# A change to a kernel

A Trainium2 kernel in raw Bass. Each change is traced through the code before it is run; then its result is given, and at the end why.

## The inputs

From the reference program:

~~~python
kernel_name = 'mk_prb_d2_jaxref_r8_b79b87'
~~~

The reference program's inputs, by name, type and shape:

~~~text
L0_attn_x: float32 [2, 2048, 256]
L0_attn_norm1_w: float32 [256]
L0_attn_wq: float32 [256, 128]
L0_attn_wk: float32 [256, 128]
L0_attn_wv: float32 [256, 256]
L0_attn_gk_w1: float32 [256, 16]
L0_attn_gk_w2: float32 [16, 128]
L0_attn_gk_b: float32 [128]
L0_attn_wg: float32 [256, 256]
L0_attn_gnorm_w: float32 [32]
L0_attn_wo: float32 [256, 256]
L0_attn_ffn_norm_w: float32 [256]
L0_attn_w_gate: float32 [256, 704]
L0_attn_w_up: float32 [256, 704]
L0_attn_w_down: float32 [704, 256]
L0_ffn_gate_w: float32 [14, 256]
L0_ffn_cls_w: float32 [14, 256]
L0_ffn_extra_scale: float32 [14]
L0_ffn_extra_bias: float32 [14]
L0_ffn_wg: float32 [14, 176, 256]
L0_ffn_wu: float32 [14, 176, 256]
L0_ffn_wd: float32 [14, 256, 176]
L0_ffn_sg: float32 [352, 256]
L0_ffn_su: float32 [352, 256]
L0_ffn_sd: float32 [256, 352]
L1_attn_norm_w: float32 [256]
L1_attn_in_proj_w: float32 [6448, 256]
L1_attn_conv_w: float32 [3072, 4]
L1_attn_conv_b: float32 [3072]
L1_attn_dt_bias: float32 [48]
L1_attn_A_log: float32 [48]
L1_attn_D_param: float32 [48]
L1_attn_inner_norm_w: float32 [3072]
L1_attn_out_proj_w: float32 [256, 3072]
L1_attn_conv_state: float32 [1, 3072, 3]
L1_attn_ssm_state: float32 [1, 48, 128, 64]
L1_ffn_router_w: float32 [256, 16]
L1_ffn_gate_w: float32 [16, 256, 96]
L1_ffn_up_w: float32 [16, 256, 96]
L1_ffn_down_w: float32 [16, 96, 256]
~~~

## The kernel

This version passes the check below. Parts that the changes do not touch are left out, as marked.

~~~python
from contextlib import ExitStack
import concourse.bass as bass
from concourse import mybir
F32 = mybir.dt.float32
F32R = mybir.dt.float32r
U32 = mybir.dt.uint32
I32 = mybir.dt.int32
ACT = mybir.ActivationFunctionType
ALU = mybir.AluOpType
AX = mybir.AxisListType
P = 128
B, T, D = 2, 2048, 256
KD = D // P
TS = 512
NS = T // TS
NJ = TS // P
# ... lines 17 to 24 left out
HM, PH, NST = 48, 64, 128
# ... lines 26 to 35 left out
XW = D + XTRA
FIRST_ROW = max(NB, B * NB1) * P
OUT_ROWS = FIRST_ROW + 2 * B * T
_cols = {}
# ... lines 40 to 45 left out
    _cols[_n] = (_at, _at + _w)
# ... lines 47 to 67 left out
def rsqrt(act, ph, out, x, eps, name):
    act.activation(out, x, ACT.Ln, bias=eps).then_inc(ph[name + "_ln"], 1)
    need(act, ph, **{name + "_ln": 1})
    act.activation(out, out, ACT.Exp, scale=-0.5).then_inc(ph[name], 1)
def program(nc, xT, table, gla_w, gla_wo, wbc, moe0, ffn0, moe1, mamba, a_dram, outT):
    ctx = ExitStack()
    with ctx:
        pool = [ctx.enter_context(nc.semaphore(f"sig{i}")) for i in range(118)]
        assert [s.num for s in pool] == list(range(pool[0].num, pool[0].num + len(pool)))
        def sb(name, shape, dt=F32, where=ctx):
            return where.enter_context(nc.sbuf_tensor(name, shape, dt))
        bank = ctx.enter_context(nc.psum_tensor("bank", [P, 8, TS], F32))
        tab = sb("tab", [P, TABLE_W])
        def col(name):
            a, b = _cols[name]
            return tab[:, a:b]
        def colk(name, k=KD):
            return col(name).rearrange("p (k c) -> p k c", k=k)
        ident = col("ident")
        swdge = {n: ctx.enter_context(nc.semaphore(n)) for n in
                 [f"group{r}" for r in range(4)] + [f"put{r}" for r in range(4)] + [f"home{a}{r}" for a in range(2) for r in range(4)] +
                 ["vec", "weights", "ordered0", "ordered1"] + [f"sent{b}{r}" for b in range(B) for r in range(4)]}
        down_drams = (nc.dram_tensor("down0_scratch", (2, IN0 // 2, E0, D), F32, kind="Internal").ap(),
                      nc.dram_tensor("down1_scratch", (IN1, NE, D), F32, kind="Internal").ap())
# ... lines 92 to 94 left out
        a_drams = (a_dram, nc.dram_tensor("a_scratch1", (HM, T), F32, kind="Internal").ap())
        ea_drams = tuple(nc.dram_tensor(f"ea_scratch{b}", (HM, T), F32, kind="Internal").ap() for b in range(B))
        dec_dram = nc.dram_tensor("dec_scratch", (B * NS * HM * NJ,), F32, kind="Internal").ap()
        f_dram = nc.dram_tensor("f_scratch", (B * NS, 2, P, KD, TS), F32, kind="Internal").ap()
        ffn_dram = nc.dram_tensor("ffn_split", (ffn0.shape[0] + -(-SH0 // P), P, 2 * MLP_W), F32, kind="Internal").ap()
        acc_dram = nc.dram_tensor("acc_scratch", (B, P, KD, T), F32, kind="Internal").ap()
        rows_dram = nc.dram_tensor("rows_scratch", (B * T, D), F32, kind="Internal").ap()
        sorted_dram = nc.dram_tensor("sorted_scratch", (NB * P, XW), F32, kind="Internal").ap()
        out_dram = nc.dram_tensor("expert_scratch", (OUT_ROWS, D), F32, kind="Internal").ap()
        sorted1_dram = nc.dram_tensor("sorted1_scratch", (B * NB1 * P, XW), F32, kind="Internal").ap()
        out1_dram = nc.dram_tensor("expert1_scratch", (OUT_ROWS, D), F32, kind="Internal").ap()
        home = sb("home", [P, B * T // P + 1])
        with ExitStack() as own:
            disp = {n: sb("disp_" + n, shape, dt, own) for n, shape, dt in (
                ("place", [P, 2, B * T // P], U32), ("expert", [P, NB], I32), ("of_block", [P, NB], F32))}
            disp["home"] = home
            layer0(nc, pool, bank, table, tab, vec_dram, xT, gla_w, gla_wo, ffn0, mamba, ffn_dram, wi_dram, wo_dram, acc_dram, moe0, moe1, down_drams, rows_dram,
                   sorted_dram, disp, swdge, col, colk)
            experts(nc, pool, bank, moe0, down_drams[0], sorted_dram, sorted1_dram, out_dram, disp, swdge, col)
        st = {n: sb(n, shape) for n, shape in (
            ("b_tok", [P, B * T // P, NST]),
            ("c_feat", [P, B * T]),
            ("cb", [P, B * T // P, P]),
            ("a_tok", [P, B * T // P, HM]),
            ("w_tok", [P, B * T // P, HM]))}
        with ExitStack() as own:
# ... lines 121 to 127 stand in the diff
def places(dve, p, n0, E, NG, one, pick, comb, ranks, sums, tmp, past, numbers, count, found, base, out):
    def made(n):
        dve.wait_ge(p, n0 + n)
    def eg(a):
        return a.rearrange("p (e g) -> p e g", e=E)
# ... lines 133 to 146 left out
    dve.tensor_tensor(below, upto, total, ALU.subtract).then_inc(p, 1)
    dve.tensor_scalar(parts.unsqueeze(2), eg(upto)[:, :, NG - 1:NG], 1.0 / P, (P - 0.5) / P, ALU.mult, ALU.add).then_inc(p, 1)
    made(8)
    dve.tensor_tensor(eg(sel), parts.unsqueeze(2).broadcast_to([P, E, NG]),
                      numbers[:, 1, 0:NG].unsqueeze(1).broadcast_to([P, E, NG]), ALU.is_ge).then_inc(p, 1)
# ... lines 152 to 156 left out
    dve.tensor_tensor(first, upto_b, blocks, ALU.subtract).then_inc(p, 1)
    for i in range(2):
        dve.tensor_tensor(past[i], numbers[:, 1, i * HB:(i + 1) * HB].unsqueeze(2).broadcast_to([P, HB, E]),
                          upto_b.unsqueeze(1).broadcast_to([P, HB, E]), ALU.is_gt).then_inc(p, 1)
# ... lines 161 to 165 left out
    dve.tensor_tensor(pick, pick, one, ALU.subtract).then_inc(p, 1)
    made(19)
    dve.tensor_scalar(out["expert"], numbers[:, 0], float(E - 1), 0.0, ALU.min, ALU.add).then_inc(p, 1)
    dve.tensor_tensor(ge(pos), ge(pos), starts.unsqueeze(1).broadcast_to([P, NG, E]), ALU.add).then_inc(p, 1)
# ... lines 170 to 186 left out
def own_row(dve, ph, partition, n, spot, home, slot):
    dve.scalar_tensor_tensor(home[:, slot], partition, float(n * P), spot[:, slot], ALU.add, ALU.max).then_inc(ph["home"], 1)
IN_TABLE = "places() counts the experts whose rows have ended, from 0 on, and takes the least of that and the last expert"
def layer0(nc, pool, bank, table, tab, vec_dram, xT, gla_w, gla_wo, ffn0, m_dram, ffn_dram, wi_dram, wo_dram, acc_dram, moe0, moe1, down_drams, rows_dram,
           sorted_dram, disp, swdge, col, colk):
    G = B * NS
# ... lines 193 to 197 left out
    with ExitStack() as own:
        def sb(name, shape, dt=F32):
            return own.enter_context(nc.sbuf_tensor("l0_" + name, shape, dt))
# ... lines 201 to 203 left out
        small = sb("small", [P, 2])
# ... lines 205 to 211 left out
        home = disp["home"]
# ... lines 213 to 216 left out
        ph = Phase(nc, pool)
        with (nc.sbuf_tensor("l0_home", [P, NG + 1], I32) as home_int,
              nc.Block(no_gpsimd_drain=True) as block):
            @block.sync
            def _(sp):
                sp.dma_start(x[:], xT[0, :, :, 0:TS]).then_inc(ph["x"], 16)
                sp.dma_start(tab[:], table).then_inc(ph["table"], 16)
# ... lines 224 to 227 left out
                sp.wait_ge(ph["table"], 16)
            @block.gpsimd
            def _(pl):
                pl.iota(home_int[:, 0:NG], [[2 * P, NG]], base=FIRST_ROW, channel_multiplier=2).then_inc(ph["home"], 1)
                pl.iota(home_int[:, NG:NG + 1], [[0, 1]], base=0, channel_multiplier=1).then_inc(ph["home"], 1)
            @block.vector
            def _(dve):
                dve.memset(state[:], 0.0)
                dve.memset(zeros[:], 0.0)
                dve.wait_ge(ph["home"], 2)
                dve.tensor_copy(home[:], home_int[:]).then_inc(ph["homes"], 1)
# ... lines 239 to 241 left out
                dve.wait_ge(ph["table"], 16)
# ... lines 243 to 254 left out
        g_l, g_m, cum, rest, eb, enb = (sb(n, [P, TS]) for n in ("g_l", "g_m", "cum", "rest", "eb", "enb"))
# ... lines 256 to 274 left out
        ph = Phase(nc, pool)
        ROWS = (slice(0, CH), slice(CH, 2 * CH))
        SPLITS = NT + NCT
        PER = 4
        def done(eng, name, g, per=1):
            if g >= 0:
                eng.wait_ge(ph[name], (g + 1) * per)
# ... lines 282 to 289 left out
        def at(g):
# ... lines 291 to 305 left out
        with nc.Block(no_gpsimd_drain=True) as block:
            @block.sync
            def _(sp):
# ... lines 309 to 341 left out
                def clear(a):
                    n = sorted_dram.shape[0] // G
                    rows = sorted_dram[a * n:(a + 1) * n].rearrange("(r p) d -> p r d", p=P)
                    sp.dma_start(rows, zeros[:].unsqueeze(1).broadcast_to([P, n // P, XW])).then_inc(ph["cleared"], 16)
# ... lines 346 to 360 left out
                def kept_sum(g):
                    bb, ts = at(g)
                    done(sp, "evac", g)
                    sp.dma_start(acc_dram[bb, :, :, ts], base[:, g % 3]).then_inc(ph[f"kept{g % 3}"], 16)
# ... lines 365 to 378 left out
                for k in BEATS:
# ... lines 380 to 388 left out
                    if has(a + 1) and a >= 0:
                        bb, ts = at(a + 1)
                        done(sp, "base", a)
                        sp.dma_start(x[:], xT[bb, :, :, ts]).then_inc(ph["x"], 16)
# ... lines 393 to 413 left out
                bb, ts = at(G - 1)
                done(sp, "evac", G - 1)
                sp.dma_start(acc_dram[bb, :, :, ts], base[:, (G - 1) % 3]).then_inc(ph[f"kept{(G - 1) % 3}"], 16)
# ... lines 417 to 640 left out
            def _(act):
# ... lines 642 to 644 left out
                def turned(c):
# ... lines 646 to 861 left out
            def _(dve):
# ... lines 863 to 919 left out
                    dve.scalar_tensor_tensor(rt["one"][:, :, 0:E0], rt["gate"][:], 1.0, lg[:, :, E0:2 * E0],
                                             ALU.add, ALU.mult).then_inc(ph["gated"], 1)
# ... lines 922 to 1003 left out
                def out_norm(c):
# ... lines 1005 to 1011 left out
                    dve.scalar_tensor_tensor(xo[:], xo[:], small[:, 0:1], sgate[:, c % 2], ALU.mult, ALU.mult).then_inc(ph["og"], 1)
                def out_low(c):
                    done(dve, "og_hi", c)
                    done(dve, "gla_ps", c - 1)
                    dve.tensor_tensor(og_lo[:], xo[:], og_hi[:].bitcast(F32), ALU.subtract).then_inc(ph["og_lo"], 1)
                def keys(a):
# ... lines 1018 to 1024 left out
                    dve.tensor_tensor(kl[:], bank[:, 3, :], rest[:], ALU.mult).then_inc(ph["kl"], 1)
# ... lines 1026 to 1034 left out
                def hidden_low(f, t):
# ... lines 1036 to 1038 left out
                    dve.tensor_tensor(u_lo[:, n % 2], su[:, n % 2], u_hi[:, n % 2].bitcast(F32), ALU.subtract).then_inc(ph["u_lo"], 1)
# ... lines 1040 to 1045 left out
                def attention_weights():
# ... lines 1047 to 1050 left out
                    dve.tensor_tensor(w_lo[:], w_raw, w_hi[:].bitcast(F32), ALU.subtract).then_inc(ph["w_lo"], 1)
                    dve.tensor_tensor(wo_lo[:], wo_raw, wo_hi[:].bitcast(F32), ALU.subtract).then_inc(ph["w_lo"], 1)
                def centre(a):
                    done(dve, "mean", a)
                    dve.tensor_tensor(xc[:], x[:], both(bank[:, 2, :]), ALU.subtract).then_inc(ph["xc"], 1)
# ... lines 1056 to 1061 left out
                for k in BEATS:
# ... lines 1063 to 1103 left out
                    for t in range(2, NT):
                        if has(f):
                            hidden(f, t)
                        if t == 4 and has(f):
                            done(dve, "s_hi", f)
                            dve.tensor_tensor(h_lo[:], xn[:, f % 3], h_hi[:].bitcast(F32), ALU.subtract).then_inc(ph["s_lo"], 1)
# ... lines 1110 to 1131 left out
def experts(nc, pool, bank, moe0, down_dram, sorted_dram, sorted1_dram, out_dram, disp, swdge, col):
# ... lines 1133 to 1135 left out
    with ExitStack() as own:
        def sb(name, shape, dt=F32, where=own):
            return where.enter_context(nc.sbuf_tensor("ex_" + name, shape, dt))
# ... lines 1139 to 1141 left out
        with ExitStack() as setup:
# ... lines 1143 to 1150 left out
            with nc.Block(no_gpsimd_drain=True) as block:
# ... lines 1152 to 1164 left out
                def _(act):
                    for i in range(NI):
                        act.wait_ge(ph[f"raw{i % RG}"], (i // RG + 1) * 16)
                        for k in range(KD):
                            act.activation(columns(gu_hi, i, k), tile_of(i, k), ACT.Copy).then_inc(ph["high"], 1)
                        if i in DOWN_AT:
                            h = DOWN_AT.index(i)
                            act.wait_ge(ph[f"down{h}"], 32)
                            act.activation(wd_hi[:, :, h, :], wd_raw[:, h], ACT.Copy).then_inc(ph["down_high"], 1)
# ... lines 1174 to 1185 left out
        with ExitStack() as blocks:
            RX, RO, RH = 4, 4, 8
# ... lines 1188 to 1190 left out
            spot, home = sb("spot", [P, RH, 1], F32, blocks), sb("home", [P, RH, 1], U32, blocks)
# ... lines 1192 to 1198 left out
            def done(eng, name, n):
                if n >= 0:
                    eng.wait_ge(ph[name], n + 1)
# ... lines 1202 to 1207 left out
            with nc.Block(no_gpsimd_drain=True) as block:
                @block.sync
                def _(sp):
                    for n in range(USED0):
                        done(sp, "xt", n - RX)
                        done(sp, "spot", n - RX)
                        sp.dma_start(x[:, n % RX], sorted_dram[rows(n)]).then_inc(ph[f"x{n % RX}"], 16)
                        if n == RX:
                            sp.wait_ge(ph["zeros"], 1)
                        if n >= RX:
                            m = n - RX
                            for i in range(m * NCLEAR // (USED0 - RX), (m + 1) * NCLEAR // (USED0 - RX)):
                                sp.dma_start(sorted1_dram[rows(i)], zeros[:]).then_inc(ph["cleared"], 16)
# ... lines 1221 to 1284 left out
                def _(act):
# ... lines 1286 to 1299 left out
                    def out(n):
# ... lines 1301 to 1304 left out
                        act.activation(y[:, n % RO], bank[:, OUT + n % 2, 0:D], ACT.Copy, scale=weight[:, n % RH, :]).then_inc(ph["y"], 1)
# ... lines 1306 to 1315 left out
                def _(dve):
                    def low(n):
                        done(dve, "x_hi", n)
                        dve.tensor_tensor(x_lo[:, n % 2].rearrange("p k t -> p (k t)"), bank[:, XT + n % 2, 0:D],
                                          x_hi[:, n % 2].rearrange("p k t -> p (k t)").bitcast(F32), ALU.subtract).then_inc(ph["x_lo"], 1)
# ... lines 1321 to 1325 left out
                    def weigh(n):
                        done(dve, "spot", n)
                        own_row(dve, ph, partition, n, spot, home, n % RH)
# ... lines 1329 to 1337 left out
                    def hidden_low(n):
                        done(dve, "h_hi", n)
                        dve.scalar_tensor_tensor(h_lo[:, n % 2].rearrange("p q t -> p (q t)"), bank[0:HH, HT + n % 2, 0:D], 0.5,
                                                 h_hi[:, n % 2].rearrange("p q t -> p (q t)").bitcast(F32), ALU.mult, ALU.subtract)\
                            .then_inc(ph["h_lo"], 1)
                    dve.memset(zeros[:], 0.0).then_inc(ph["zeros"], 1)
                    for k in BEATS:
                        if has(k + 2):
                            low(k + 2)
                            choice(k + 2)
                        if has(k):
                            gated(k)
                        if has(k - 1):
                            hidden_low(k - 1)
# ... lines 1352 to 1358 stand in the diff
    with ExitStack() as own:
# ... lines 1360 to 1366 stand in the diff
        xc, sq = sb("xc", [P, KD, TS]), sb("sq", [P, KD, TS])
        ln = sb("ln", [P, 2, TS])
        xn = sb("xn", [P, 2, KD, TS])
        hm = sb("hm", [P, KD, TS])
# ... lines 1371 to 1379 stand in the diff
        ph = Phase(nc, pool)
        def done(eng, name, g, per=1):
            if g >= 0:
                eng.wait_ge(ph[name], (g + 1) * per)
        def has(g):
            return 0 <= g < G
        def at(g):
            return g // NS, slice(g % NS * TS, (g % NS + 1) * TS)
        def both(t):
            return t.unsqueeze(1).broadcast_to([P, KD, TS])
        def groups(g):
            return slice(g * NJ, (g + 1) * NJ)
        def wide(t):
            return t.broadcast_to([P, NJ, NE])
# ... lines 1394 to 1397 left out
        with nc.Block(no_gpsimd_drain=True) as block:
            @block.sync
            def _(sp):
                def fetch(g):
                    bb, ts = at(g)
                    if g >= RA:
                        sp.wait_ge(ph[f"kept{g % RA}"], g // RA * 16)
                    sp.dma_start(acc[:, g % RA], acc_dram[bb, :, :, ts]).then_inc(ph[f"acc{g % RA}"], 16)
                def expert_rows(g):
                    done(sp, "turned", g - 2)
                    sp.dma_start(ring[:, g % 2].rearrange("p j c d -> p j (c d)"),
                                 rows_out[FIRST_ROW + 2 * g * TS:FIRST_ROW + 2 * (g + 1) * TS].rearrange("(j p c) d -> p j (c d)", p=P, c=2))\
# ... lines 1410 to 1415 stand in the diff
                    a, b, c = k, k - 1, k - 2
                    if has(a + 1):
                        fetch(a + 1)
                    if a and has(a + 1):
                        expert_rows(a + 1)
                    if has(b):
                        bb, ts = at(b)
                        done(sp, "base", b)
                        sp.dma_start(acc_dram[bb, :, :, ts], acc[:, b % RA]).then_inc(ph[f"kept{b % RA}"], 16)
                        done(sp, "f_lo", b)
                        sp.dma_start(f_dram[b, 0], f_hi[:].bitcast(F32)).then_inc(ph["f_kept"], 16)
                        sp.dma_start(f_dram[b, 1], f_lo[:].bitcast(F32)).then_inc(ph["f_kept"], 16)
# ... lines 1428 to 1439 stand in the diff
            def _(pe):
                def rows_turned(a):
                    done(pe, "x_tok", a - 3)
                    pe.wait_ge(ph[f"in{a % 2}"], (a // 2 + 1) * 16)
                    for j in range(NJ):
                        for k in range(KD):
                            for c in range(2):
                                i = pe.matmul(bank[:, k, j * P:(j + 1) * P], ring[:, a % 2, j, c, k * P:(k + 1) * P], col("ident"),
                                              start=c == 0, stop=c == 1)
                    i.then_inc(ph["turned"], 1)
                def steps(c):
# ... lines 1451 to 1458 stand in the diff
                    done(pe, "tok", c - 2)
                    for j in range(NJ):
                        for k in range(KD):
                            i = pe.matmul(bank[:, 3, j * NE:(j + 1) * NE], xn[:, c % 2, k, j * P:(j + 1) * P],
                                          colk("router1")[:, k, :], start=k == 0, stop=k == KD - 1)
# ... lines 1464 to 1475 left out
                def project(c):
# ... lines 1477 to 1480 left out
                    for m in range(2):
                        for k in range(KD):
                            cs = slice(m * P, m * P + P)
# ... lines 1484 to 1486 left out
                def token_rows(c):
                    done(pe, "acc_sum", min(c + 2, G - 1))
                    for j in range(NJ):
                        for k in range(KD):
                            o = (j % 2) * D + k * P
                            i = pe.transpose(bank[:, j // 2, o:o + P], xn[:, c % 2, k, j * P:(j + 1) * P], col("ident"))
                    i.then_inc(ph["xt"], 1)
                def turn(c):
# ... lines 1495 to 1498 left out
                    for j in range(NJ):
                        i = pe.transpose(bank[:, 7, j * P:(j + 1) * P], b_feat[:, j * P:(j + 1) * P], col("ident"))
                    i.then_inc(ph["bt_ps"], 1)
                def scores(c):
                    done(pe, "c_feat", c)
                    for j in range(NJ):
                        o = c * TS + j * P
                        i = pe.matmul(bank[:, 4, j * P:(j + 1) * P], b_feat[:, j * P:(j + 1) * P],
                                      st["c_feat"][:, o:o + P], start=True, stop=True)
                    i.then_inc(ph["cb_ps"], 1)
                def tokens(c):
                    done(pe, "wend", c)
# ... lines 1511 to 1518 stand in the diff
                    done(pe, "b_tok", (bb + 1) * NS - 1)
                    n = NG * NE
                    pick = pick_all[:, bb * NG:(bb + 1) * NG, :].rearrange("p g e -> p (g e)")
                    pe.matmul(bank[:, 7, 0:n], col("causal128"), pick, start=True, stop=True)
                    pe.matmul(bank[:, 7, n:2 * n], col("mean"), pick, start=True, stop=True).then_inc(ph["ranks"], 1)
                for k in BEATS:
# ... lines 1525 to 1538 left out
                    if has(c):
                        token_rows(c)
                        turn(c)
                        scores(c)
                    if has(a):
# ... lines 1544 to 1555 stand in the diff
                        done(act, "var", b)
                        done(act, "hm", b - 1, KD)
                        done(act, "xn", b - 1)
                        done(act, "small", 0)
                        act.activation(ln[:, 0, :], bank[:, 2, :], ACT.Ln, bias=small[:], scale=1.0 + 1e-5).then_inc(ph["rr_ln"], 1)
                        act.activation(ln[:, 1, :], bank[:, 2, :], ACT.Ln, bias=col("eps5")).then_inc(ph["ln_out"], 1)
                    if has(c):
                        done(act, "u", c)
                        act.activation(lnu, u, ACT.Ln).then_inc(ph["lnu"], 1)
                    if has(b):
                        done(act, "ln_out", b)
                        act.activation(ln[:, 1, :], ln[:, 1, :], ACT.Exp, scale=-0.5).then_inc(ph["rstd"], 1)
                        done(act, "rr_ln", b)
# ... lines 1569 to 1575 stand in the diff
                    if has(c - 1):
                        done(act, "at_ps", c - 1)
                        for m, n in ((0, "a_tok"), (1, "w_tok")):
                            i = act.activation(st[n][:, groups(c - 1), :].rearrange("p j h -> p (j h)"),
                                               bank[:, 3, 64 + m * NJ * HM:64 + (m + 1) * NJ * HM], ACT.Copy)
                        i.then_inc(ph["tok"], 1)
                    if has(c):
                        done(act, "bc_ps", c)
                        act.activation(b_feat[:], bank[:, 4, :], ACT.Copy).then_inc(ph["b_feat"], 1)
                        act.activation(st["c_feat"][:, c * TS:(c + 1) * TS], bank[:, 5, :], ACT.Copy).then_inc(ph["c_feat"], 1)
                    if has(b):
                        done(act, "hm", b, KD)
                        done(act, "bc_ps", b - 1)
                        done(act, "f_kept", b - 1, 32)
                        act.activation(f_hi[:], hm[:], ACT.Copy).then_inc(ph["f_hi"], 1)
# ... lines 1591 to 1594 left out
                    if has(c):
                        done(act, "xt", c)
                        act.activation(x_all[:, groups(c), 0:D].rearrange("p (q j) d -> p q j d", q=2),
                                       bank[:, 0:2, :].rearrange("p q (j d) -> p q j d", j=2), ACT.Copy).then_inc(ph["x_tok"], 1)
                        done(act, "bt_ps", c)
                        act.activation(st["b_tok"][:, groups(c), :].rearrange("p j n -> p (j n)"), bank[:, 7, :], ACT.Copy)\
                            .then_inc(ph["b_tok"], 1)
                        done(act, "a", c)
                        act.activation(ends[:], a_log[:, P - 1::P], ACT.Exp).then_inc(ph["ends"], 1)
                        done(act, "ends", c)
                        act.activation(ru, a_log, ACT.Exp).then_inc(ph["ea"], 1)
                        done(act, "rest", c)
                        act.activation(rest, rest, ACT.Exp).then_inc(ph["wend"], 1)
            @block.gpsimd
            def _(pl):
                for k in BEATS:
# ... lines 1611 to 1615 left out
                    if k in SCATTER:
                        done(pl, "place", 0, PLACE_OPS)
                        done(pl, "x_tok", NS - 1)
                        for n in range(*SCATTER[k]):
                            for i in range(2):
                                m = 2 * n + i
                                if m >= 4:
                                    pl.wait_ge(swdge[f"sent0{m % 4}"], m // 4 * 16)
                                pl.indirect_dma_start(sorted_dram[:], bass.IndirectOffsetOnAxis(ap=disp1["place"][:, i, n:n + 1], axis=0),
# ... lines 1625 to 1631 stand in the diff
                dve.tensor_copy(w_hi[:], w_raw).then_inc(ph["w_hi"], 1)
                done(dve, "w_hi", 0)
                dve.tensor_tensor(w_lo[:], w_raw, w_hi[:].bitcast(F32), ALU.subtract).then_inc(ph["w_lo"], 1)
                for k in BEATS:
                    a, b, c = k, k - 1, k - 2
# ... lines 1637 to 1643 stand in the diff
                        dve.tensor_copy(rt["lg"][:], bank[:, 3, 0:NJ * NE].rearrange("p (j e) -> p j e", j=NJ)).then_inc(ph["lg"], 1)
                        done(dve, "u", c)
                        dve.tensor_scalar_add(d, u, -1.0).then_inc(ph["d"], 1)
                        done(dve, "lg", c)
                        dve.tensor_reduce(rt["m"][:, :, 0:1], rt["lg"][:], AX.X, ALU.max).then_inc(ph["rmax"], 1)
                        done(dve, "d", c)
                        dve.tensor_tensor(corr, ez, d, ALU.subtract).then_inc(ph["c"], 1)
                        done(dve, "rmax", c)
                        dve.tensor_tensor(rt["sh"][:], rt["lg"][:], wide(rt["m"][:, :, 0:1]), ALU.subtract).then_inc(ph["shifted"], 1)
                    if has(a):
                        dve.wait_ge(ph[f"acc{a % RA}"], (a // RA + 1) * 16)
                        done(dve, "turned", a)
                        dve.tensor_tensor(acc[:, a % RA], bank[:, 0:KD, :], acc[:, a % RA], ALU.add).then_inc(ph["acc_sum"], 1)
                    if has(b):
# ... lines 1658 to 1664 left out
                        for i in range(KD):
                            dve.scalar_tensor_tensor(hm[:, i, :], xc[:, i, :], col("norm_m")[:, i:i + 1], ln[:, 0, :],
                                                     ALU.mult, ALU.mult).then_inc(ph["hm"], 1)
                    if has(a):
                        done(dve, "mean", a)
                        done(dve, "xn", a - 1)
                        done(dve, "hm", a - 1, KD)
                        dve.tensor_tensor(xc[:], acc[:, a % RA], both(bank[:, 2, :]), ALU.subtract).then_inc(ph["xc"], 1)
                    if has(c):
                        done(dve, "c", c)
                        done(dve, "ru", c)
                        dve.tensor_tensor(d, corr, ru, ALU.mult).then_inc(ph["cr"], 1)
# ... lines 1677 to 1680 left out
                        dve.tensor_tensor(dt, lnu, d, ALU.add).then_inc(ph["sp"], 1)
# ... lines 1682 to 1684 left out
                        done(dve, "mx", c)
                        dve.tensor_tensor(dt, dt, mx, ALU.add).then_inc(ph["dt"], 1)
# ... lines 1687 to 1689 left out
                        done(dve, "neg", 0)
                        dve.tensor_scalar_mul(adt, dt, neg_a[:, 1:2]).then_inc(ph["adt"], 1)
                        done(dve, "prob", c)
                        for j in range(NJ):
# ... lines 1694 to 1708 stand in the diff
                        dve.tensor_tensor(f_lo[:], hm[:], f_hi[:].bitcast(F32), ALU.subtract).then_inc(ph["f_lo"], 1)
                    if has(c):
                        js = groups(c)
                        one, pick, comb = one_all[:, js, :], pick_all[:, js, :], comb_all[:, js, :]
# ... lines 1713 to 1720 left out
                        dve.tensor_copy(x_all[:, js, XW - 1:XW], home[:, js].unsqueeze(2)).then_inc(ph["homes"], 1)
                        io = col("iota")[:, 0:NE].unsqueeze(1).broadcast_to([P, NJ, NE])
# ... lines 1723 to 1732 left out
                        dve.tensor_tensor(st["cb"][:, js, :], bank[:, 4, :].rearrange("p (j t) -> p j t", j=NJ),
                                          col("causal128").unsqueeze(1).broadcast_to([P, NJ, P]), ALU.mult).then_inc(ph["cb"], 1)
                    bb = routed(k + 1)
                    if bb is not None:
                        done(dve, "ranks", bb)
                        js = slice(bb * NG, (bb + 1) * NG)
                        if bb:
                            done(dve, "turned", G - 1)
# ... lines 1741 to 1750 left out
def experts1(nc, pool, bank, moe1, down_dram, sorted_dram, rows_out, acc_dram, disp1, partition, swdge, x_all, col):
    G = B * NS
# ... lines 1753 to 1763 left out
    with ExitStack() as own:
        def sb(name, shape, dt=F32, where=own):
            return where.enter_context(nc.sbuf_tensor("ey_" + name, shape, dt))
# ... lines 1767 to 1769 left out
        with ExitStack() as setup:
# ... lines 1771 to 1777 left out
            def half(h):
# ... lines 1779 to 1783 left out
            with nc.Block(no_gpsimd_drain=True) as block:
                @block.sync
                def _(sp):
                    sp.wait_ge(swdge["ordered1"], NI * 16)
                    for h in range(2):
                        sp.dma_start(wd_raw[:, half(h)], down_dram[:, half(h)]).then_inc(ph[f"down{h}"], 16)
# ... lines 1790 to 1800 left out
                def _(act):
                    for i in range(NI):
                        if i in (0, RG // 2):
                            h = i // (RG // 2)
                            act.wait_ge(ph[f"down{h}"], 16)
                            act.activation(wd_hi[:, half(h)], wd_raw[:, half(h)], ACT.Copy).then_inc(ph["down_high"], 1)
                        act.wait_ge(ph[f"raw{i}"], 16)
                        for k in range(KD):
                            act.activation(columns(gu_hi, i, k), tile_of(i, k), ACT.Copy).then_inc(ph["high"], 1)
# ... lines 1810 to 1821 left out
        RX, RO, RH = 4, 4, 8
        x = sb("x", [P, RX, XW])
        mine, weight = sb("mine", [P, RH, 2]), sb("weight", [P, RH, 1])
        spot, home = sb("spot", [P, RH, 1]), sb("home", [P, RH, 1], U32)
# ... lines 1826 to 1833 left out
        ph = Phase(nc, pool)
        def done(eng, name, n, per=1):
            if n >= 0:
                eng.wait_ge(ph[name], (n + 1) * per)
# ... lines 1838 to 1850 left out
        with nc.Block(no_gpsimd_drain=True) as block:
            @block.sync
            def _(sp):
                def expert_rows(u):
# ... lines 1855 to 1859 left out
                    sp.dma_start(ring[:, u % RU], rows_out[a:a + 2 * P].rearrange("(p c) d -> p c d", c=2)).then_inc(ph[f"in{u % RU}"], 16)
                def fetch(u):
                    if u >= RU:
                        sp.wait_ge(ph[f"kept{u % RU}"], u // RU * 16)
                    sp.dma_start(acc[:, u % RU], acc_dram[0, :, :, u * P:(u + 1) * P]).then_inc(ph[f"acc{u % RU}"], 16)
                def keep(u):
                    done(sp, "sum", u)
                    sp.dma_start(acc_dram[0, :, :, u * P:(u + 1) * P], acc[:, u % RU]).then_inc(ph[f"kept{u % RU}"], 16)
                sent(sp, 0)
                for k in range(-2 - RX, N + 3):
                    n = k + 2 + RX
                    if has(n):
# ... lines 1872 to 1875 left out
                        sp.dma_start(x[:, n % RX], sorted_dram[rows(n)]).then_inc(ph[f"x{n % RX}"], 16)
# ... lines 1877 to 1885 left out
            def _(pe):
# ... lines 1887 to 1905 left out
                def turn_hidden(n):
                    done(pe, "h", n)
                    done(pe, "h_lo", n - 1)
                    pe.transpose(bank[0:HH, HT, 0:P], h[:, n % 2, :], col("ident")).then_inc(ph["ht"], 1)
# ... lines 1910 to 1919 left out
                def rows_turned(u):
# ... lines 1921 to 1924 left out
                    i.then_inc(ph["turned"], 1)
# ... lines 1926 to 1943 left out
            def _(act):
# ... lines 1945 to 1953 left out
                def hidden_high(n):
                    done(act, "ht", n)
                    done(act, "out", n - 2)
                    act.activation(h_hi[:, n % 2], bank[0:HH, HT, 0:P], ACT.Copy, scale=0.5).then_inc(ph["h_hi"], 1)
                def out(n):
# ... lines 1959 to 1962 left out
                    act.activation(y[:, n % RO], bank[:, OUT, 0:D], ACT.Copy, scale=weight[:, n % RH, :]).then_inc(ph["y"], 1)
# ... lines 1964 to 1985 left out
            def _(dve):
                def low(n):
                    done(dve, "x_hi", n)
                    dve.tensor_tensor(x_lo[:, n % 2].rearrange("p k t -> p (k t)"), bank[:, IN + n % 2, 0:D],
                                      x_hi[:, n % 2].rearrange("p k t -> p (k t)").bitcast(F32), ALU.subtract).then_inc(ph["x_lo"], 1)
# ... lines 1991 to 1997 left out
                def hidden_low(n):
                    done(dve, "h_hi", n)
                    dve.scalar_tensor_tensor(h_lo[:, n % 2], bank[0:HH, HT, 0:P], 0.5, h_hi[:, n % 2].bitcast(F32),
                                             ALU.mult, ALU.subtract).then_inc(ph["h_lo"], 1)
# ... lines 2002 to 2042 left out
def ssm(nc, pool, bank, m_dram, wi_dram, wo_dram, a_drams, ea_drams, dec_dram, acc_dram, rows_out, f_dram, outT, st, vec_dram, swdge, tab, col):
    with ExitStack() as own:
        def sb(name, shape, dt=F32):
            return own.enter_context(nc.sbuf_tensor(name, shape, dt))
        b_tok, c_feat, cb, a_tok, w_tok = (st[n] for n in ("b_tok", "c_feat", "cb", "a_tok", "w_tok"))
        G = B * NS
        N, R, HALF = G * NCT, 3, NCT // 2
# ... lines 2050 to 2076 left out
        row = tab[:, a:a + RR * D].rearrange("p (a d) -> p a d", a=RR)
        part_acc = [tab[:, a:a + D].rearrange("p (k t) -> p k t", k=KD) for a in (_cols[n][0] for n in ("mean", "causal64", "router0"))]
        ph = Phase(nc, pool)
        def done(eng, name, g, per=1):
            if g >= 0:
                eng.wait_ge(ph[name], (g + 1) * per)
        def landed(eng, name, g, per=16):
# ... lines 2084 to 2096 left out
        with nc.Block(no_gpsimd_drain=True) as block:
            @block.sync
            def _(sp):
# ... lines 2100 to 2107 left out
                def since_start(g):
                    done(sp, "t1", g - R)
                    t, s = g % NCT, g // NCT
                    for h in range(2):
                        src = ea_drams[s // NS][2 * t + h:2 * t + h + 1, step(s)].rearrange("o t -> (o t)")
# ... lines 2113 to 2279 left out
            def _(act):
# ... lines 2281 to 2293 left out
                def differences(g, h):
# ... lines 2295 to 2298 left out
                    for j in range(NJ):
                        i = act.activation(mt[:, h, chunk(j)], a_wide[:, g % R, h, chunk(j)], ACT.Relu,
                                           bias=a_tok[:, s * NJ + j, 2 * t + h:2 * t + h + 1], scale=-1.0)
# ... lines 2302 to 2312 left out
                def decays(g):
                    done(act, "arg", g)
                    for q in range(2):
                        ts = slice(q * TS // 2, (q + 1) * TS // 2)
# ... lines 2317 to 2354 left out
            def _(pl):
                def decayed(g):
                    s = g // NCT
                    done(pl, "intra", g - 1)
                    for q in range(2):
                        done(pl, "ex", g * 2 + q)
                        js, ts = slice(s * NJ + q * 2, s * NJ + q * 2 + 2), slice(q * TS // 2, (q + 1) * TS // 2)
# ... lines 2362 to 2386 left out
                def edge(s, half, i):
                    ts = slice(half * HALF, (half + 1) * HALF)
                    n = 6 * (2 * s + half)
                    src = halo[:, ts, :] if s % NS else vec[:, ts, 8:11]
# ... lines 2391 to 2521 left out
def kernel(**inputs):
# ... lines 2523 to 2601 left out
    a_dram = nc.dram_tensor("a_scratch", (HM, T), F32, kind="Internal").ap()
    out = nc.dram_tensor("out_dram", (B, P, KD, T), F32, kind="ExternalOutput").ap()
# ... lines 2604 to 2607 left out
~~~

## The check

Each version is built for the chip and then run in the instruction-level simulator with its race detector on. The run must end, and the outputs must be finite and agree with the reference within bounds. A version can fail by a data race, a semaphore race, a deadlock, NaN or inf, wrong values, a read of memory that it has not written, or a refusal by the build. The simulator fills memory that was never written with NaN and refuses most reads of bytes that still belong to an earlier tile.

## Change 1, to the kernel above

~~~diff
--- before.py
+++ after.py
@@ -121,7 +121,7 @@
             disp1 = {n: sb("disp1_" + n, shape, dt, own) for n, shape, dt in (
                 ("place", [P, 2, B * T // P], U32), ("expert", [P, B * NB1], I32), ("of_block", [P, B * NB1], F32))}
             x_all = sb("x_all", [P, B * T // P, XW], F32, own)
-            front(nc, pool, bank, wbc, acc_dram, out_dram, sorted1_dram, f_dram, a_drams, ea_drams, dec_dram, home, disp1, swdge,
+            front(nc, pool, bank, table, wbc, acc_dram, out_dram, sorted1_dram, f_dram, a_drams, ea_drams, dec_dram, home, disp1, swdge,
                   st, x_all, col, colk)
             experts1(nc, pool, bank, moe1, down_drams[1], sorted1_dram, out1_dram, acc_dram, disp1, home[:, B * T // P:], swdge, x_all, col)
         ssm(nc, pool, bank, mamba, wi_dram, wo_dram, a_drams, ea_drams, dec_dram, acc_dram, out1_dram, f_dram, outT, st, vec_dram, swdge, tab, col)
@@ -1352,7 +1352,7 @@
                         if has(k + 2):
                             weigh(k + 2)
             ph.clear()
-def front(nc, pool, bank, wbc, acc_dram, rows_out, sorted_dram, f_dram, a_drams, ea_drams, dec_dram, home, disp1, swdge,
+def front(nc, pool, bank, table, wbc, acc_dram, rows_out, sorted_dram, f_dram, a_drams, ea_drams, dec_dram, home, disp1, swdge,
           st, x_all, col, colk):
     G = B * NS
     NG = NS * NJ
@@ -1360,7 +1360,9 @@
         def sb(name, shape, dt=F32):
             return own.enter_context(nc.sbuf_tensor("fr_" + name, shape, dt))
         w_hi, w_lo = sb("bc_hi", [P, KD, D], F32R), sb("bc_lo", [P, KD, D], F32R)
-        neg_a, small = sb("neg_a", [HM, 2]), sb("small", [P, 1])
+        neg_a, small = sb("neg_a", [P, 2]), sb("small", [P, 1])
+        wdt, heads = sb("wdt", [P, KD, PH]), sb("heads", [P, 2])
+        HALVES, TH = (slice(0, HM), slice(PH, PH + HM)), TS // 2
         RA = 3
         acc = sb("acc", [P, RA, KD, TS])
         ring = sb("ring", [P, 2, NJ, 2, D])
@@ -1371,9 +1373,9 @@
         w_raw = hm[:, 0, :].rearrange("p (k d) -> p k d", k=KD)
         f_hi, f_lo = sb("f_hi", [P, KD, TS], F32R), sb("f_lo", [P, KD, TS], F32R)
         b_feat = sb("b_feat", [P, TS])
-        q = sb("dt_q", [HM, 12, TS])
+        q = sb("dt_q", [P, 12, TH])
         absz, ez, u, lnu, d, corr, ru, mx, dt, adt, a_log, rest = (q[:, i, :] for i in range(12))
-        ends = sb("dt_ends", [HM, NJ])
+        ends = sb("dt_ends", [P, NJ // 2])
         rt = router_tiles(sb, "rt_")
         one_all, pick_all, comb_all = (sb(n, [P, G * NJ, NE]) for n in ("one_all", "pick_all", "comb_all"))
         count, numbers, found = sb("count", [P, 5, NE]), sb("numbers", [P, 2, NB1]), sb("found", [P, 2, NG])
@@ -1410,6 +1412,10 @@
                         .then_inc(ph[f"in{g % 2}"], 16)
                 expert_rows(0)
                 fetch(0)
+                done(sp, "cleared_heads", 0)
+                a = _cols["dt_bias"][0]
+                for h in HALVES:
+                    sp.dma_start(heads[h], table[0:HM, a:a + 2]).then_inc(ph["heads"], 16)
                 sp.dma_start(w_raw, wbc).then_inc(ph["raw"], 16)
                 expert_rows(1)
                 for k in BEATS:
@@ -1428,12 +1434,14 @@
                     if has(c):
                         bb, ts = at(c)
                         done(sp, "ea", c)
-                        sp.dma_start(a_drams[bb][:, ts], a_log).then_inc(ph["a_out"], 16)
-                        sp.dma_start(ea_drams[bb][:, ts], ru).then_inc(ph["a_out"], 16)
-                        sp.dma_start(dec_dram[c * (HM * NJ):(c + 1) * (HM * NJ)].rearrange("(h j) -> h j", h=HM),
-                                     ends[:]).then_inc(ph["a_out"], 16)
+                        ends_out = dec_dram[c * (HM * NJ):(c + 1) * (HM * NJ)].rearrange("(h j) -> h j", h=HM)
+                        for i, h in enumerate(HALVES):
+                            half = slice(ts.start + i * TH, ts.start + (i + 1) * TH)
+                            sp.dma_start(a_drams[bb][:, half], a_log[h]).then_inc(ph["a_out"], 16)
+                            sp.dma_start(ea_drams[bb][:, half], ru[h]).then_inc(ph["a_out"], 16)
+                            sp.dma_start(ends_out[:, i * NJ // 2:(i + 1) * NJ // 2], ends[h]).then_inc(ph["a_out"], 16)
                 done(sp, "f_kept", G - 1, 32)
-                done(sp, "a_out", G - 1, 48)
+                done(sp, "a_out", G - 1, 96)
                 for r in range(RA):
                     sp.wait_ge(ph[f"kept{r}"], ((G - 1 - r) // RA + 1) * 16)
             @block.tensor
@@ -1451,8 +1459,11 @@
                     done(pe, "hm", c, KD)
                     done(pe, "mx", c - 1)
                     done(pe, "absz", c - 1)
+                    done(pe, "wdt", 0, 2)
                     for k in range(KD):
-                        i = pe.matmul(bank[0:HM, 6, :], colk("wdt")[:, k, :], hm[:, k, :], start=k == 0, stop=k == KD - 1)
+                        for h in range(2):
+                            i = pe.matmul(bank[h * PH:(h + 1) * PH, 6, 0:TH], wdt[:, k, :], hm[:, k, h * TH:(h + 1) * TH],
+                                          start=k == 0, stop=k == KD - 1)
                     i.then_inc(ph["dt_ps"], 1)
                 def logits(c):
                     done(pe, "xn", c)
@@ -1511,8 +1522,9 @@
                     done(pe, "lg", min(c + 1, G - 1))
                     for m, src in ((0, a_log), (1, rest)):
                         for j in range(NJ):
-                            o = 64 + (m * NJ + j) * HM
-                            i = pe.transpose(bank[:, 3, o:o + HM], src[:, j * P:(j + 1) * P], col("ident")[0:HM, 0:HM])
+                            o, h = 64 + (m * NJ + j) * HM, HALVES[j // (NJ // 2)]
+                            at = j % (NJ // 2) * P
+                            i = pe.transpose(bank[:, 3, o:o + HM], src[h, at:at + P], col("ident")[h, h])
                     i.then_inc(ph["at_ps"], 1)
                 def ranks(bb):
                     done(pe, "comb", (bb + 1) * NS - 1)
@@ -1544,12 +1556,13 @@
                         variance(a)
             @block.scalar
             def _(act):
-                act.activation(neg_a[:, 0:1], col("A_log")[0:HM], ACT.Exp).then_inc(ph["rate"], 1)
+                act.wait_ge(ph["heads"], 32)
+                act.activation(neg_a[:, 0:1], heads[:, 1:2], ACT.Exp).then_inc(ph["rate"], 1)
                 for k in BEATS:
                     a, b, c = k, k - 1, k - 2
                     if has(c):
                         done(act, "dt_ps", c)
-                        act.activation(absz, bank[0:HM, 6, :], ACT.Abs, bias=col("dt_bias")[0:HM]).then_inc(ph["absz"], 1)
+                        act.activation(absz, bank[:, 6, 0:TH], ACT.Abs, bias=heads[:, 0:1]).then_inc(ph["absz"], 1)
                         done(act, "absz", c)
                         act.activation(ez, absz, ACT.Exp, scale=-1.0).then_inc(ph["ez"], 1)
                     if has(b):
@@ -1569,7 +1582,7 @@
                         act.activation(ln[:, 0, :], ln[:, 0, :], ACT.Exp, scale=-0.5).then_inc(ph["rr"], 1)
                     if has(c):
                         done(act, "lnu", c)
-                        done(act, "a_out", c - 1, 48)
+                        done(act, "a_out", c - 1, 96)
                         act.activation(ru, lnu, ACT.Exp, scale=-1.0).then_inc(ph["ru"], 1)
                         done(act, "shifted", c)
                         act.activation(rt["ex"][:], rt["sh"][:], ACT.Exp).then_inc(ph["rexp"], 1)
@@ -1625,7 +1638,10 @@
                                                       x_all[:, n, :], None).then_inc(swdge[f"sent0{m % 4}"], 16)
             @block.vector
             def _(dve):
+                dve.memset(heads[:], 0.0).then_inc(ph["cleared_heads"], 1)
                 dve.memset(small[:], 1e-10).then_inc(ph["small"], 1)
+                dve.memset(wdt[:, :, HM:PH], 0.0).then_inc(ph["wdt"], 1)
+                dve.tensor_copy(wdt[:, :, 0:HM], colk("wdt")).then_inc(ph["wdt"], 1)
                 done(dve, "rate", 0)
                 dve.tensor_scalar_mul(neg_a[:, 1:2], neg_a[:, 0:1], -1.0).then_inc(ph["neg"], 1)
                 dve.wait_ge(ph["raw"], 16)
@@ -1637,7 +1653,7 @@
                     if has(c):
                         done(dve, "dt_ps", c)
                         done(dve, "absz", c)
-                        dve.tensor_scalar(mx, bank[0:HM, 6, :], col("dt_bias")[0:HM], 0.0, ALU.add, ALU.max).then_inc(ph["mx"], 1)
+                        dve.tensor_scalar(mx, bank[:, 6, 0:TH], heads[:, 0:1], 0.0, ALU.add, ALU.max).then_inc(ph["mx"], 1)
                         done(dve, "ez", c)
                         dve.tensor_scalar_add(u, ez, 1.0).then_inc(ph["u"], 1)
                         done(dve, "logits", c)
@@ -1694,15 +1710,15 @@
                             dve.max(rt["top"][:, j, :], rt["pr"][:, j, :]).then_inc(ph["top"], 1)
                         done(dve, "adt", c)
                         done(dve, "at_ps", c - 1)
-                        done(dve, "a_out", c - 1, 48)
-                        dve.tensor_tensor_scan(a_log, col("scan128")[0:HM], adt, 0.0, ALU.mult, ALU.add).then_inc(ph["a"], 1)
+                        done(dve, "a_out", c - 1, 96)
+                        dve.tensor_tensor_scan(a_log, col("scan128")[:, 0:TH], adt, 0.0, ALU.mult, ALU.add).then_inc(ph["a"], 1)
                         done(dve, "top", c, NJ)
                         for j in range(NJ):
                             dve.max_index(rt["idx"][:, j, :], rt["top"][:, j, :], rt["pr"][:, j, :]).then_inc(ph["idx"], 1)
                         done(dve, "a", c)
-                        a3 = a_log.rearrange("p (j t) -> p j t", j=NJ)
-                        dve.tensor_tensor(rest.rearrange("p (j t) -> p j t", j=NJ),
-                                          a3[:, :, P - 1:P].broadcast_to([HM, NJ, P]), a3, ALU.subtract).then_inc(ph["rest"], 1)
+                        a3 = a_log.rearrange("p (j t) -> p j t", j=NJ // 2)
+                        dve.tensor_tensor(rest.rearrange("p (j t) -> p j t", j=NJ // 2),
+                                          a3[:, :, P - 1:P].broadcast_to([P, NJ // 2, P]), a3, ALU.subtract).then_inc(ph["rest"], 1)
                     if has(b):
                         done(dve, "f_hi", b)
                         done(dve, "bc_ps", b - 1)
~~~

### Trace

1. The diff, in order.
- The call and the signature of `front` gain `table`.
- `neg_a` grows from [48,2] to [128,2]. `wdt` [P,2,64], `heads` [P,2], `HALVES` (0:48, 64:112) and `TH` = 256 are new.
- `q` goes from [48,12,512] to [128,12,256]. `ends` becomes [P,2].
- SP: waits on `cleared_heads`, then two DMAs into `heads`, semaphore `heads`. Each output store is split in two, so `a_out` goes from 48 to 96 per step.
- PE `steps`: bank 6 is written as two partition halves of 256 columns, after a wait on `wdt`.
- PE `tokens`: transposes from partition 0 or 64 into bank 3.
- ACT: waits on `heads`, then takes Exp, Abs and bias over 128 partitions. Its `a_out` wait changes.
- DVE: memsets of `heads` and `wdt`, a copy into `wdt`, a full-partition `mx`, a scan over 256 columns, and `rest` with two chunks.

2. Names and space. `program` has `table` as a parameter and passes it on; `layer0` uses it as the DMA source for `tab[:]`, so it is a DRAM tensor of the same layout. `q` shrinks from 24576 to 12288 bytes per partition, while `wdt` adds 512 and `heads` 8. Space falls.
In `tokens` the local `at` hides the function `at`. The function is printed whole and calls no `at(...)`, and the SP code that does call it is another scope. In SP, `a = _cols[...]` is overwritten by `a, b, c = k, k - 1, k - 2` before its next use.

3. The start of `heads`. DVE runs `dve.memset(heads[:], 0.0)` and increments `cleared_heads` to 1. SP issues `expert_rows(0)` (a wait on g - 2 = -2, so none) and `fetch(0)`, then waits for 1. The DMAs raise `heads` to 32, and ACT waits for 32, the full count of both, so no partial completion can satisfy it.
Is there a cycle? DVE goes on to `small` and `wdt`, then waits on `rate`. ACT gives `rate` after `heads`, and SP needs only the first DVE memset. No cycle.
Does DVE read `heads` unordered in `mx`? DVE has passed `done(dve, "rate", 0)`, and ACT ran that only after 32. Ordered through ACT.

4. Contents of `heads`. `table[0:HM, a:a + 2]` starts at the column of `dt_bias`, and column 1 is used as A_log. This is right only if `A_log` is the next column, each of width 1. Both were used as [48,1] operands, which supports the width; the order stands in lines 40 to 45, which are left out. This stays open.

5. `wdt`. Columns 48:64 are zeroed, columns 0:48 copied from `colk("wdt")` [P,2,48], and each increments `wdt` by 1. `done(pe, "wdt", 0, 2)` waits for 2, so both have landed before the first matmul.

6. Bank 6. Order for one step: k=0 h=0 (start, partitions 0:64), k=0 h=1 (start, partitions 64:128), k=1 h=0 (stop), k=1 h=1 (stop). Does the second start clear the bits of the first group? The PSUM page of the Trainium skill gives a zero region as the bank times the 32-partition quadrants written, and says that groups in different quadrants of one bank are independent. The halves are quadrants 0–1 and 2–3, so k=1 accumulates in each.
Shapes: stationary [128,64], moving [128,256], output [64,256] fp32, 1024 bytes within one bank. The output starts at 0 and 64, legal column positions. The two halves are different column tiles with the same rows, not different row tiles.
Reuse: `done(pe, "mx", c - 1)` and `done(pe, "absz", c - 1)` cover both readers. ACT's `absz` and DVE's `mx` both read bank 6; `done(dve, "absz", c)` still separates them.

7. Padding rows 48:64 and 112:128. The weights are zero there, so PSUM is written with 0 and `heads` is 0. Then `absz`=0, `ez`=1, `u`=2, `d`=1, `corr`=0, and `ru`=exp(-ln 2). `neg_a` is exp(0)=1, then -1. `adt` is finite, and `col("scan128")` comes from the full load of `tab`, so every partition has been written. The values there are not printed, but none of these rows is sent out or transposed: stores use `a_log[h]`, `ru[h]`, `ends[h]`. A zero or one there leaves everything finite.

8. The scan. The half at partition 64 begins at token 256, a multiple of 128, and the old scan restarted by the `scan128` mask. Column 0 of each half uses the initial 0.0, and column 128 uses the same mask column as before. Values for chunks 0,1 lie in rows 0:48 and for 2,3 in rows 64:112. `a3` has NJ // 2 = 2 chunks, 2 × 128 = 256. `a_log[:, P - 1::P]` selects 127 and 255, two values, which fits `ends`.

9. Stores. For c=0, i=0: columns 0:256 from rows 0:48; i=1: 256:512 from 64:112. `ends_out` slices are `0*4//2`=0 to 2, then 2 to 4. For c=5, bb=1 and `ts.start`=512: halves 512:768 and 768:1024. For c=7: 1536:1792 and 1792:2048, the end of T. Six DMAs × 16 = 96 per step; ACT, DVE and the final SP wait all say 96. SP issues step c only after `ea` of c, and ACT reaches that after its wait for 96·c, so later increments cannot fill an earlier wait.

10. Transposes. j=0,1: `src[0:48, 0/128 ...]` with `ident[0:48, 0:48]`. j=2,3: `src[64:112, 0/128 ...]` with `ident[64:112, 64:112]`, again an identity block. Both operands start at 64, a legal row position. Output offsets 64 + (m·4+j)·48 end at 64+384=448, inside the bank. Values match the old chunks, and `done(pe, "wend", c)` covers both sources.

11. Do these transposes collide? j=1 sits in rows 0:48 and j=2 in rows 64:112, with no wait between, and both write bank 3 over all 128 partitions at different columns. The PSUM page warns that TensorE writes from different row tiles of one tiling mode into one bank × quadrant raise a collision. The TensorE page has matmuls starting and completing in program order, but it also lets different row groups overlap, so that order does not remove the hazard on silicon. A detector that models row tiles within TensorE would flag this as a bank conflict; one that compares bytes or distinct engines would not, as the columns are disjoint and the queue is one. The printed lines do not settle which applies.

12. DVE operand rules. All widened operands start at partition 0, so quadrants agree. `tensor_scalar` reads one PSUM tensor plus an SBUF scalar, legal. The `neg_a` scalar is [P,1] for [P,256].

13. Weighing. Counts, halves, padding and startup order close. Two things stay open: the column order of `dt_bias` and `A_log` (would give F), and row-tile writes into bank 3 (would give B). Neither follows with certainty in the simulator. The riskiest new access is the pair of halves in bank 6, closed by the quadrant rule with `bank[h * PH:(h + 1) * PH, 6, 0:TH]`. The forecast is a pass, with B the likeliest alternative.

Verdict before the run: it passes the check (chance of passing: 66 in 100).

### Result

The version failed with a data race.

~~~text
PsumBankConflict: PSUM bank conflict (core 0): PE WRITE(bank) and the earlier PE WRITE(bank) both use PSUM bank 3, partitions 0-31, and nothing orders them: the earlier instruction is PE instruction #4145 and engine PE is only synchronized with PE instructions through #4115. PSUM collision: two Tensor Engine matmuls from different row tiles (stationary operands at SBUF partitions 0 and 64, tiling mode 64x128) write the same PSUM bank quadrant (partitions 0-127 and 0-127) without ordering. The PE array runs different row tiles of one tiling mode concurrently; on trn2 this is NRT error 1004 (PSUM_COLLISION) at 4 or more fp32 columns per matmul and silently wrong sums at 1-2 columns.
Prior Instruction I-15844 :  PE Matmult out=[dt.float32@bank_set+1648:[[4096, 128], [1, 48]]] in=[dt.float32@tab_set:[[2392, 48], [1, 48]], dt.float32@fr_dt_q_set+2688:[[3072, 48], [1, 128]]] start_tensor_calc=True stop_tensor_calc=True is_transpose=True tile_size=(64, 128) tile_position=(0, 0) 
Current Instruction I-15845 :  PE Matmult out=[dt.float32@bank_set+1696:[[4096, 128], [1, 48]]] in=[dt.float32@tab_set+153152:[[2392, 48], [1, 48]], dt.float32@fr_dt_q_set+199168:[[3072, 48], [1, 128]]] start_tensor_calc=True stop_tensor_calc=True is_transpose=True tile_size=(64, 128) tile_position=(64, 0) 
~~~

## Trying a fix

Step 11 found it: in `tokens`, I-15844 is the m=0, j=1 transpose (tile_position (0, 0), offset 1648 in bank 3) and I-15845 is j=2 (tile (64, 0), offset 1696). Nothing orders them. One transpose over rows 0:112 carries both halves in one row tile.

~~~diff
--- before.py
+++ after.py
@@ -1521,9 +1521,9 @@
                     done(pe, "wend", c)
                     done(pe, "lg", min(c + 1, G - 1))
+                    W = PH + HM
                     for m, src in ((0, a_log), (1, rest)):
-                        for j in range(NJ):
-                            o, h = 64 + (m * NJ + j) * HM, HALVES[j // (NJ // 2)]
-                            at = j % (NJ // 2) * P
-                            i = pe.transpose(bank[:, 3, o:o + HM], src[h, at:at + P], col("ident")[h, h])
+                        for j in range(NJ // 2):
+                            o = 64 + (m * (NJ // 2) + j) * W
+                            i = pe.transpose(bank[:, 3, o:o + W], src[0:W, j * P:(j + 1) * P], col("ident")[0:W, 0:W])
                     i.then_inc(ph["at_ps"], 1)
                 def ranks(bb):
@@ -1590,6 +1590,9 @@
                         done(act, "at_ps", c - 1)
                         for m, n in ((0, "a_tok"), (1, "w_tok")):
-                            i = act.activation(st[n][:, groups(c - 1), :].rearrange("p j h -> p (j h)"),
-                                               bank[:, 3, 64 + m * NJ * HM:64 + (m + 1) * NJ * HM], ACT.Copy)
+                            W = NJ // 2 * (PH + HM)
+                            turned = bank[:, 3, 64 + m * W:64 + (m + 1) * W].rearrange("p (j h) -> p j h", j=NJ // 2)
+                            for r, h in enumerate(HALVES):
+                                o = (c - 1) * NJ + r * (NJ // 2)
+                                i = act.activation(st[n][:, o:o + NJ // 2, :], turned[:, :, h], ACT.Copy)
                         i.then_inc(ph["tok"], 1)
                     if has(c):
~~~

All four transposes now start at partition 0, so no second row tile exists. Their 4 × 112 columns from 64 end at 512, exactly the bank; ACT takes columns 0:48 and 64:112 of each block. Rows 48:64 are finite, and no semaphore or count changes. Columns 448:512 are newly written, which a left-out line could likely use only if it names bank 3. The left-out order of `dt_bias` and `A_log` stays the larger risk. Chance of passing: 82 in 100.

The patched version passed the check.

The pass confirms the patched transposes and ACT copies, and the `dt_bias` and `A_log` order; the patched version was not run on a chip. The patch cures the fault and adds no wait. It writes bank 3 up to its last column and doubles the copies into `a_tok` and `w_tok` to four. The remark on columns 448:512 guessed at left-out lines. No other printed place needs mending.

## Why change 1 failed

The rule that decides the case is in the Trainium skill's PSUM page: TensorE writes from different row tiles of one tiling mode into one bank × quadrant collide when nothing orders them, whatever their columns.

Before the change, `src[:, j * P:(j + 1) * P]` with `col("ident")[0:HM, 0:HM]` began at partition 0 each time, and that one row tile protected the loop.

The fault is real on the chip too: the page gives error 1004 for 4 or more fp32 columns per matmul.

The trace in hindsight. Step 11 found the very pair, j=1 and j=2, and cited the right rule. It then left the matter with "The printed lines do not settle which applies", and step 13 discounted it with "Neither follows with certainty in the simulator". Step 13 also called the bank 6 halves "the riskiest new access", which was false: the bank 3 transposes were. Disjoint columns are no protection under a rule that goes by bank × quadrant, and the result counts this conflict as a data race. `HALVES[j // (NJ // 2)]` and `bank[:, 3, o:o + HM]` showed both row tiles and the shared bank before the run.

Step 10 closed start 64 as "a legal row position", which settles legality and not ordering. Step 4's open question about the column order is no fault: the patched version keeps those lines. The two writes of step 6 are column tiles on disjoint partitions, and the patched version keeps them too.

To carry over. When a change moves the stationary operand of some matmuls or transposes to another start partition, check whether two row tiles of one tiling mode write the same PSUM bank and quadrant without a wait; disjoint columns and one shared queue do not protect them.
